# A change to a kernel

A Trainium2 kernel in raw Bass. Each change is traced through the code before it is run; then its result is given, and at the end why.

## The inputs

The reference program's inputs, by name, type and shape:

~~~text
x: float32 [2, 512, 128]
ctx_1024: float32 [2, 154, 128]
mask_BxS2_bf1: bool [2, 154]
L0_xattn_gm: float32 [128]
L0_xattn_bm: float32 [128]
L0_xattn_gl: float32 [128]
L0_xattn_bl: float32 [128]
L0_xattn_Wq: float32 [128, 1024]
L0_xattn_Wk: float32 [128, 1024]
L0_xattn_Wv: float32 [128, 1024]
L0_xattn_Wo: float32 [1024, 128]
L0_ffn_gate_w: float32 [16, 128]
L0_ffn_gate_bias: float32 [16]
L0_ffn_w1: float32 [16, 64, 128]
L0_ffn_w2: float32 [16, 128, 64]
L0_ffn_w3: float32 [16, 64, 128]
L0_ffn_ws1: float32 [64, 128]
L0_ffn_ws2: float32 [128, 64]
L0_ffn_ws3: float32 [64, 128]
~~~

## The kernel

This version passes the check below. Parts that the changes do not touch are left out, as marked.

~~~python
from contextlib import ExitStack
import concourse.bass as bass
from concourse import mybir
F32 = mybir.dt.float32
F32R = mybir.dt.float32r
BF16 = mybir.dt.bfloat16
U8 = mybir.dt.uint8
ACT = mybir.ActivationFunctionType
ALU = mybir.AluOpType
AX = mybir.AxisListType
P = 128
B, S, D = 2, 512, 128
CTX = 154
HEADS, DH = 16, 64
PAIRS = HEADS // 2
UNITS = B * PAIRS
SCALE = DH ** -0.5
EPS = 1e-5
QT = S // P
REM = CTX - P
RW = 32
MAIN = P + S
KEYS = MAIN + RW
HALF = KEYS // 2
KT = 1 + MAIN // P
KEY_AT = [0] + [RW + P * t for t in range(KT - 1)]
C_LAT = RW + P
E_N, INTER = 16, 64
GROUPS, TOPK_GROUPS, TOPK = 4, 2, 4
GE = E_N // GROUPS
CH = E_N * INTER // P
W13 = (E_N + 1) * INTER
CHUNKS = [(0, c) for c in range(CH + 1)] + [(1, CH)] + [(1, c) for c in range(CH)]
NCH = CH + 1
BIG = 1e30
STU = KT
LAST_SUMS = 2
COMB_AT = 10
def build(nc, ctx, xt, xT, cx, mask, maskT, lngb, wqkv, wo, gate_w, gate_b, w1, w3, w2, ws2, ident, sel, own, out):
    def sb(name, shape, dt=F32):
        return ctx.enter_context(nc.sbuf_tensor(name, shape, dt))
    def sem(name):
        return ctx.enter_context(nc.semaphore(name))
    x_tok = sb("x_tok", [P, B * QT, D])
    c_tok = sb("c_tok", [P, B, 2, D])
    acc = sb("acc", [P, B, S])
    gb = sb("gb", [P, 4])
    mrow_u8 = sb("mrow_u8", [P, B, CTX], U8)
    mcol_u8 = sb("mcol_u8", [P, 2, B], U8)
    valid = sb("valid", [P, B, RW + P])
    lat0 = sb("lat0", [P, B, RW + P])
    kbias = sb("kbias", [P, 2, B])
    idf = sb("idf", [P, P])
    ones = sb("ones", [P, DH])
    eps = sb("eps", [P, 1])
    warm = sb("warm", [P, 1])
    stats = sb("stats", [P, B, 6, 6])
    mv = sb("mv", [P, B, 6, 2])
# ... lines 59 to 67 left out
    QH = [sb(f"QH{u}", [P, S], F32R) for u in range(2)]
    QL = [sb(f"QL{u}", [P, S], F32R) for u in range(2)]
    KH = [sb(f"KH{u}", [P, KEYS], F32R) for u in range(2)]
    KL = [sb(f"KL{u}", [P, KEYS], F32R) for u in range(2)]
    QR = sb("QR", [P, S], F32R)
    KR = sb("KR", [P, P], F32R)
    V = [sb(f"V{u}", [P, KT, P]) for u in range(2)]
    nm2 = sb("nm2", [P, QT, 2, 2])
    nmw = sb("nmw", [P, QT, 2, DH])
    PR = [sb(f"PR{u}", [P, KT, 2, S]) for u in range(2)]
    SUM = [sb(f"SUM{u}", [P, 2, S]) for u in range(2)]
# ... lines 79 to 83 left out
    gbias = sb("gbias", [P, E_N])
    w1s = sb("w1s", [P, W13])
    w3s = sb("w3s", [P, W13])
    w13_hi = sb("w13_hi", [P, 2, W13], F32R)
    w13_lo = sb("w13_lo", [P, 2, W13], F32R)
# ... lines 89 to 109 left out
    comb_rows = nc.dram_tensor("comb_rows", [B, E_N, S], F32, kind="Internal").ap()
    sil = [sb(f"sil{u}", [P, S]) for u in range(2)]
    hT = [sb(f"hT{u}", [P, S]) for u in range(3)]
    def pb(name, banks):
        return ctx.enter_context(nc.psum_tensor(name, [P, banks * 512], F32))
    psX = [pb(f"psX{a}", 2) for a in range(2)]
    psS = [pb(f"psS{a}", 2) for a in range(2)]
    left = [t[:, 0:512] for t in psX]
    right = [t[:, 512:1024] for t in psX]
    ld_x, ld_c, ld_s, ld_w, ld_f = (sem(n) for n in ("ld_x", "ld_c", "ld_s", "ld_w", "ld_f"))
    ld_qk, ld_v, ld_wo, ld_x1, ld_m, ld_mT = (sem(n) for n in ("ld_qk", "ld_v", "ld_wo", "ld_x1", "ld_m", "ld_mT"))
    mask_ready, rsd_ready, pool_normed, comb_out, comb_stored = (
        sem(n) for n in ("mask_ready", "rsd_ready", "pool_normed", "comb_out", "comb_stored"))
    cb_loaded = [sem(f"cb_loaded{c}") for c in range(CH)]
    bias_ready, con_normed = sem("bias_ready"), sem("con_normed")
    kv_high, kv_low, wq_high, wq_low = (sem(n) for n in ("kv_high", "kv_low", "wq_high", "wq_low"))
    ld_w13, w13_high, w13_low, x2_low = (sem(n) for n in ("ld_w13", "w13_high", "w13_low", "x2_low"))
    var_ready, sd_ready, pre_pe, pre_pool = sem("var_ready"), sem("sd_ready"), sem("pre_pe"), sem("pre_pool")
    rows_normed, kv_ready = sem("rows_normed"), sem("kv_ready")
    k_done, q_done, v_done = sem("k_done"), sem("q_done"), sem("v_done")
    sm_done, mrow_done, st_done, pv_done = sem("sm_done"), sem("mrow_done"), sem("st_done"), sem("pv_done")
    den_turned, den_inv, joined = sem("den_turned"), sem("den_inv"), sem("joined")
    den_done, wo_done = sem("den_done"), sem("wo_done")
    rows_out, q_hi, k_hi, v_out, exp_done = (sem(n) for n in ("rows_out", "q_hi", "k_hi", "v_out", "exp_done"))
    q_lo, k_lo, max_done, rden_done, on_done, acc_done = (
        sem(n) for n in ("q_lo", "k_lo", "max_done", "rden_done", "on_done", "acc_done"))
# ... lines 136 to 142 left out
    def turn_bank(b):
        return left[0] if b == 0 else psS[1][:, 512:1024]
    def sum_bank(b):
        return psS[1][:, 0:512] if b == 0 else psS[0][:, 0:512]
    def up_bank(g, k):
        return (left, right)[g % 2][k]
    key_halves = psS[0][:, :].rearrange("p (a n) -> p a n", a=2)[:, :, 0:HALF]
    def routed(g):
        return g - sum(c == CH for _, c in CHUNKS[:g])
    def kept(g):
        b, c = CHUNKS[g]
        return b == 1 and c < CH
    h_kept = [t[:, h, :] for t in SUM for h in range(2)] + [t[:, S * k:S * k + S] for t in (w1s, w3s) for k in range(2)]
    def h_tile(g):
        return h_kept[CHUNKS[g][1]] if kept(g) else hT[g % 3][:, :]
    def den_bank(u):
        return psS[0][:, 0:512] if isinstance(u, int) and u == UNITS - 1 else right[1]
    def value_bank(u):
        return psS[1][:, 0:512] if isinstance(u, int) and u == UNITS - 1 else left[1]
    def out_bank(u):
        return {UNITS - 2: right[1], UNITS - 1: psS[1][:, 512:1024]}.get(u, right[0]) if isinstance(u, int) else right[0]
    def back_bank(b):
        return right[0] if b == 0 else psS[1][:, 512:1024]
# ... lines 166 to 168 left out
    PREP_POOL = 3 + 2 + 2
    POOL_DONE = PREP_POOL + 3 + 2
    TOK = B * QT
    @block.sync
    def _(sp):
# ... lines 174 to 183 left out
        sp.dma_start(mcol_u8[0:REM, 1, :], maskT[P:CTX, :]).then_inc(ld_mT, 16)
        sp.dma_start(w1s[:, :], w1).then_inc(ld_w13, 16)
        sp.dma_start(w3s[:, :], w3).then_inc(ld_w13, 16)
        sp.dma_start(wop[:, :], wo[0]).then_inc(ld_wo, 16)
        sp.dma_start(acc[:, :, :], xT.rearrange("d (b s) -> d b s", b=B)).then_inc(ld_w, 16)
# ... lines 189 to 192 left out
        def load_qk(u):
            if u == 1:
                sp.wait_ge(k_done, 1)
            else:
                sp.wait_ge(wq_low, u - 1)
            sp.dma_start(wqk[:, :, :], wqkv[u % PAIRS][:, 0:2, :]).then_inc(ld_qk, 16)
        def load_v(u):
            sp.wait_ge(v_done, u)
            sp.dma_start(wv[:, :], wqkv[u % PAIRS][:, 2, :]).then_inc(ld_v, 16)
        def load_wo(u):
            sp.wait_ge(wo_done, u)
            sp.dma_start(wop[:, :], wo[u % PAIRS]).then_inc(ld_wo, 16)
        load_qk(1)
        for u in range(UNITS):
            if u + 2 < UNITS:
                load_qk(u + 2)
            if u + 1 < UNITS:
                load_v(u + 1)
            if u >= 2:
                load_wo(u - 1)
        load_wo(UNITS - 1)
        for b in range(B):
            sp.wait_ge(comb_out, b + 1)
# ... lines 216 to 226 left out
    def _(pool):
        nc.gpsimd.memset(eps[:, :], EPS).then_inc(pre_pool, 1)
        nc.gpsimd.memset(c_tok[0:RW, :, 1, :], 0.0).then_inc(pre_pool, 1)
        nc.gpsimd.memset(mcol_u8[:, :, :], 0).then_inc(pre_pool, 1)
        nc.gpsimd.memset(low4[:, :, :], 1.0).then_inc(pre_pool, 1)
# ... lines 232 to 236 left out
        nc.gpsimd.memset(again[:, :, 0:1], 0.0).then_inc(pre_pool, 1)
        nc.gpsimd.affine_select(out=low4[:, :, :], in_=low4[:, :, :], compare_op=ALU.is_gt, fill=0.0, base=0,
                                pattern=[[1, GROUPS], [-1, GROUPS]], channel_multiplier=0).then_inc(pre_pool, 1)
        pool.wait_ge(pre_pool, PREP_POOL + 3)
        for h in range(2):
            nc.gpsimd.memset(KR[DH * h:DH * h + 1, :].bitcast(F32), 1.0).then_inc(pre_pool, 1)
        pool.wait_ge(pre_pool, POOL_DONE)
        pool.wait_ge(ld_m, 16)
        nc.gpsimd.tensor_copy(valid[:, :, RW:], mrow_u8[:, :, 0:P]).then_inc(mask_ready, 1)
        nc.gpsimd.tensor_copy(valid[:, :, 0:REM], mrow_u8[:, :, P:]).then_inc(mask_ready, 1)
        nc.gpsimd.memset(valid[:, :, REM:RW], 0.0).then_inc(mask_ready, 1)
        pool.wait_ge(mask_ready, 3)
        nc.gpsimd.tensor_scalar(lat0[:, :, :], valid[:, :, :], -1.0, 1.0, ALU.mult, ALU.add).then_inc(mask_ready, 1)
        pool.wait_ge(ld_mT, 16 * 2)
        nc.gpsimd.tensor_scalar(kbias[:, :, :], mcol_u8[:, :, :], -1.0, BIG, ALU.add, ALU.mult).then_inc(bias_ready, 1)
        for level in range(2):
            pool.wait_ge(rsd_ready, level + 1)
            for src, rows, k in lat[1]:
                nc.gpsimd.tensor_scalar(src, src, mv[0:rows, 1, k, 0:1], sd[0:rows, 1, k:k + 1],
                                        ALU.subtract, ALU.mult).then_inc(pool_normed, 1)
        def weights_low(u):
            pool.wait_ge(wq_high, u)
            nc.gpsimd.tensor_tensor(wq_lo[:, :, :], wqk[:, :, :], wq_hi[:, :, :].bitcast(F32), ALU.subtract)\
                .then_inc(wq_low, 1)
        def inputs_low(b):
            pool.wait_ge(kv_high, b + 1)
            nc.gpsimd.tensor_tensor(kv_lo[:, b, :], kvT[:, b, :], kv_hi[:, b, :].bitcast(F32), ALU.subtract)\
                .then_inc(kv_low, 1)
        def sums(u, par, split=True, tiles=KT):
            s, pr = SUM[par], PR[par]
            if split:
                weights_low(u + 2)
            pool.wait_ge(exp_done, u * STU + 2)
            nc.gpsimd.tensor_tensor(s[:, :, :], pr[:, 0], pr[:, 1], ALU.add).then_inc(sum_step if tiles > 2 else sum_done, 1)
            for t in range(2, tiles):
                pool.wait_ge(exp_done, u * STU + t + 1)
                pool.wait_ge(sum_step, u * (KT - 2) + t - 1)
                nc.gpsimd.tensor_tensor(s[:, :, :], s[:, :, :], pr[:, t], ALU.add)\
                    .then_inc(sum_step if t < tiles - 1 else sum_done, 1)
        inputs_low(0)
        weights_low(1)
        for k, w in enumerate((w1s, w3s)):
            pool.wait_ge(w13_high, k + 1)
            nc.gpsimd.tensor_tensor(w13_lo[:, k, :], w[:, :], w13_hi[:, k, :].bitcast(F32), ALU.subtract)\
                .then_inc(w13_low, 1)
        sums(0, 0)
        inputs_low(1)
        sums(1, 1)
        with pool.Fori(1, PAIRS - 1) as i:
            sums(2 * i, 0)
            sums(2 * i + 1, 1)
        sums(UNITS - 2, 0, split=False)
        pool.wait_ge(comb_done, 1)
        sums(UNITS - 1, 1, split=False, tiles=LAST_SUMS)
    @block.scalar
    def _(act):
        act.wait_ge(pre_pool, 1)
        nc.scalar.activation(warm[:, :], eps[:, :], ACT.Sqrt)
        act.dma_start(idf[:, :], ident).then_inc(ld_s, 16)
        act.dma_start(gb[:, :], lngb).then_inc(ld_s, 16)
        def deviations(b, k0, k1, count):
            act.wait_ge(var_ready, count)
            nc.scalar.activation(sd[:, b, k0:k1], mv[:, b, k0:k1, 1], ACT.Sqrt, bias=eps[:, 0:1]).then_inc(sd_ready, 1)
# ... lines 300 to 303 left out
        deviations(1, 0, QT + 2, 4)
        def q_high(u, nb):
            act.wait_ge(q_done, u + 1)
            nc.scalar.activation(QH[nb][:, :], left[0], ACT.Copy).then_inc(q_hi, 1)
        def k_high(u, nb):
            act.wait_ge(k_done, u + 1)
            nc.scalar.activation(KH[nb][:, :].rearrange("p (a n) -> p a n", a=2), key_halves, ACT.Copy).then_inc(k_hi, 1)
        def v_copy(u, par):
            act.wait_ge(v_done, u + 1)
            nc.scalar.activation(V[par][:, :, :].rearrange("p k n -> p (k n)"), psS[1][:, 0:KT * P], ACT.Copy).then_inc(v_out, 1)
        def exp_tile(u, par, b, n):
            act.wait_ge(st_done, u * STU + n + 1)
            bias = {0: dict(bias=kbias[:, 1, b:b + 1]), 1: dict(bias=kbias[:, 0, b:b + 1])}.get(n, {})
            nc.scalar.activation(PR[par][:, n, :, :].rearrange("p h s -> p (h s)"), psS[n % 2][:, :], ACT.Exp, scale=SCALE, **bias)\
                .then_inc(exp_done, 1)
        def rows(u):
            act.wait_ge(mrow_done, u + 1)
            nc.scalar.activation(QR[:, :], right[1], ACT.Copy).then_inc(rows_out, 1)
        def unit(u, par, b, split=True):
            other = 1 - par
            k_high(u + 1, other)
            v_copy(u, par)
            q_high(u + 1, other)
            rows(u)
            if split:
                weights_high(u + 2)
            for n in range(KT):
                exp_tile(u, par, b, n)
        def token_deviations(b):
            act.wait_ge(x2_stats, b + 1)
            nc.scalar.activation(sd[:, b, 0:QT], mv[:, b, 0:QT, 1], ACT.Sqrt, bias=eps[:, 0:1]).then_inc(x2_sd, 1)
        def tokens_back(b):
            act.wait_ge(x2_back, b + 1)
            nc.scalar.activation(x2T[:, b, :], back_bank(b)[:, 0:S], ACT.Copy).then_inc(x2_ready, 1)
            nc.scalar.activation(x2_hi[:, b, :], back_bank(b)[:, 0:S], ACT.Copy).then_inc(x2_high, 1)
        def gate_exp(b):
            act.wait_ge(gate_logits, b + 1)
            nc.scalar.activation(sc[:, :, :].rearrange("p t e -> p (t e)"), turn_bank(b)[:, 0:QT * E_N], ACT.Exp,
                                 scale=-1.0).then_inc(scores_done, 1)
        def comb_copy(b):
            act.wait_ge(comb_turned, b + 1)
            nc.scalar.activation(combT[b][:, :], back_bank(b)[0:E_N, 0:S], ACT.Copy).then_inc(comb_out, 1)
        def inputs_high(b):
            act.wait_ge(kv_ready, 2 * b + 2)
            nc.scalar.activation(kv_hi[:, b, :], kvT[:, b, :], ACT.Copy).then_inc(kv_high, 1)
        def weights_high(u):
            act.wait_ge(ld_qk, 16 * (u + 1))
            nc.scalar.activation(wq_hi[:, :, :], wqk[:, :, :], ACT.Copy).then_inc(wq_high, 1)
        q_high(0, 0)
        k_high(0, 0)
        inputs_high(0)
        deviations(1, 0, QT, 5)
        weights_high(1)
        act.wait_ge(bias_ready, 1)
        nc.scalar.activation(warm[:, :], kbias[:, 0, 0:1], ACT.Exp)
        act.wait_ge(ld_w13, 32)
        for k, w in enumerate((w1s, w3s)):
            nc.scalar.activation(w13_hi[:, k, :], w[:, :], ACT.Copy).then_inc(w13_high, 1)
        unit(0, 0, 0)
        inputs_high(1)
        unit(1, 1, 0)
        with act.Fori(1, PAIRS // 2) as i:
            unit(2 * i, 0, 0)
            unit(2 * i + 1, 1, 0)
        with act.Fori(PAIRS // 2, PAIRS - 1) as i:
            unit(2 * i, 0, 1)
            unit(2 * i + 1, 1, 1)
        unit(UNITS - 2, 0, 1, split=False)
        v_copy(UNITS - 1, 1)
        rows(UNITS - 1)
        token_deviations(0)
        tokens_back(0)
        gate_exp(0)
        for n in range(STU):
            exp_tile(UNITS - 1, 1, 1, n)
        comb_copy(0)
        def silu(g):
            c = CHUNKS[g][1]
            rows = P if c < CH else INTER
            act.wait_ge(up_done, g + 1)
            if g >= 2:
                if kept(g - 2):
                    act.wait_ge(h_part, routed(g - 2) + 1)
                else:
                    act.wait_ge(h_done, g - 1)
            nc.scalar.activation(sil[g % 2][0:rows, :], up_bank(g, 0)[0:rows, :],
                                 ACT.Silu).then_inc(sil_done, 1)
        for g in range(len(CHUNKS)):
            silu(g)
            if g == 4:
                token_deviations(1)
            elif g == 6:
                tokens_back(1)
            elif g == 7:
                gate_exp(1)
            elif g == COMB_AT:
                comb_copy(1)
    @block.vector
    def _(dve):
        link = [0]
        link_sem = sem("dve_link")
        def linked(ins):
            link[0] += 1
            ins.then_inc(link_sem, 1)
            dve.wait_ge(link_sem, link[0])
        linked(nc.vector.memset(mv[:, :, :, :], 1.0))
        def stats_of(b, tiles):
            for src, rows, k in tiles:
                last = nc.vector.bn_stats(stats[0:rows, b, k, :], src)
            linked(last)
            for src, rows, k in tiles:
                last = nc.vector.bn_aggr(mv[0:rows, b, k, :], stats[0:rows, b, k, :])
            return last
        def deviations_inverted(b, k0, k1, count):
            dve.wait_ge(sd_ready, count)
            return nc.vector.reciprocal(sd[:, b, k0:k1], sd[:, b, k0:k1])
        def centred(b, tiles):
            for src, rows, k in tiles:
                last = nc.vector.tensor_scalar(src, src, mv[0:rows, b, k, 0:1], sd[0:rows, b, k:k + 1],
                                               ALU.subtract, ALU.mult)
            return last
        def latents_turned(b, src):
            nc.vector.tensor_scalar(kvT[:, b, C_LAT:C_LAT + S], src, gb[:, 2:3], gb[:, 3:4], ALU.mult, ALU.add)\
                .then_inc(kv_ready, 1)
        def context_turned(b, src):
            cT = kvT[:, b, 0:C_LAT]
            linked(nc.vector.tensor_scalar(cT, src, gb[:, 0:1], gb[:, 1:2], ALU.mult, ALU.add))
            nc.vector.tensor_scalar(lat0[:, b, :], lat0[:, b, :], kvT[:, b, C_LAT:C_LAT + 1], None, ALU.mult)
            linked(nc.vector.tensor_tensor(cT, cT, valid[:, b, :], ALU.mult))
            nc.vector.tensor_tensor(cT, cT, lat0[:, b, :], ALU.add).then_inc(kv_ready, 1)
        dve.wait_ge(ld_x, 16)
        stats_of(0, lat[0]).then_inc(var_ready, 1)
# ... lines 436 to 446 left out
        dve.wait_ge(ld_s, 32)
        dve.wait_ge(pre_pe, 2)
        latents_turned(0, left[0])
        deviations_inverted(1, 0, QT + 2, 4).then_inc(rsd_ready, 1)
        dve.wait_ge(mask_ready, 4)
        dve.wait_ge(kv_ready, 1)
        dve.wait_ge(rsd_ready, 1)
        context_turned(0, psS[1][:, 0:RW + P])
        centred(1, con[1]).then_inc(con_normed, 1)
        def q_low(u, nb):
            dve.wait_ge(q_hi, u + 1)
            nc.vector.tensor_tensor(QL[nb][:, :], left[0], QH[nb][:, :].bitcast(F32), ALU.subtract).then_inc(q_lo, 1)
        def k_low(u, nb):
            dve.wait_ge(k_hi, u + 1)
            high = KH[nb][:, :].rearrange("p (a n) -> p a n", a=2).bitcast(F32)
            nc.vector.tensor_tensor(KL[nb][:, :].rearrange("p (a n) -> p a n", a=2), key_halves, high, ALU.subtract)\
                .then_inc(k_lo, 1)
        def invert(u):
            dve.wait_ge(den_done, u + 1)
            nc.vector.transpose(dturn[:, :], den_bank(u)).then_inc(den_turned, 1)
            dve.wait_ge(den_turned, u + 1)
            nc.vector.reciprocal(dinv[:, :], dturn[:, :].rearrange("p (j a) -> p j a", a=32)[:, :, 0]).then_inc(den_inv, 1)
            dve.wait_ge(den_inv, u + 1)
            nc.vector.transpose(rden[:, :].rearrange("p (j a) -> p j a", a=32),
                                dinv[:, :].unsqueeze(2).broadcast_to([P, S // 32, 32])).then_inc(rden_done, 1)
        def norm_out(u):
            dve.wait_ge(rden_done, u + 1)
            dve.wait_ge(pv_done, u + 1)
            nc.vector.tensor_tensor(on[:, :], value_bank(u), rden[:, :], ALU.mult).then_inc(on_done, 1)
        def maxima(u, ns, joint=True):
            if joint:
                dve.wait_ge(joined, u)
            for n in ns:
                dve.wait_ge(sm_done, u * 2 * QT + n + 1)
                nc.vector.tensor_reduce(nm2[:, n // 2, n % 2, :], psX[n % 2][:, :].rearrange("p (h n) -> p h n", h=2)[:, :, 0:HALF],
                                        AX.X, ALU.max, negate=True).then_inc(max_done, 1)
        def join(u):
            dve.wait_ge(max_done, (u + 1) * 2 * QT)
            if not isinstance(u, int) or u > 0:
                dve.wait_ge(mrow_done, u)
            nc.vector.tensor_tensor(nmw[:, :, :, 0], nm2[:, :, 0, :], nm2[:, :, 1, :], ALU.min).then_inc(joined, 1)
        def add_out(u, b):
            dve.wait_ge(wo_done, u + 1)
            nc.vector.tensor_tensor(acc[:, b, :], acc[:, b, :], out_bank(u), ALU.add).then_inc(acc_done, 1)
        def unit(u, par, pb=None, prev=True):
            other = 1 - par
            k_low(u + 1, other)
            q_low(u + 1, other)
            if pb is not None:
                add_out(u - 2, pb)
            if prev:
                invert(u - 1)
                norm_out(u - 1)
            else:
                dve.wait_ge(pre_pe, 3)
                latents_turned(1, left[1])
                dve.wait_ge(pre_pe, 4)
                dve.wait_ge(kv_ready, 3)
                context_turned(1, right[0][:, 0:RW + P])
            maxima(u + 1, range(2 * QT))
            join(u + 1)
        def token_stats(b):
            dve.wait_ge(x2_turned, b + 1)
            stats_of(b, turned_tiles(b)).then_inc(x2_stats, 1)
        def turned_tiles(b):
            return [(turn_bank(b)[:, P * t:P * t + P], P, t) for t in range(QT)]
        def token_norm(b):
            dve.wait_ge(x2_sd, b + 1)
            linked(nc.vector.reciprocal(sd[:, b, 0:QT], sd[:, b, 0:QT]))
            for src, rows, k in turned_tiles(b):
                last = nc.vector.tensor_scalar(x2n[:, k, :], src, mv[:, b, k, 0:1], sd[:, b, k:k + 1],
                                               ALU.subtract, ALU.mult)
            last.then_inc(x2_normed, 1)
        q_low(0, 0)
        k_low(0, 0)
        dve.wait_ge(pool_normed, QT)
        stats_of(1, lat[1]).then_inc(var_ready, 1)
        maxima(0, range(2), joint=False)
        deviations_inverted(1, 0, QT, 5).then_inc(rsd_ready, 1)
        maxima(0, range(2, 2 * QT), joint=False)
        dve.wait_ge(pre_pool, POOL_DONE)
        join(0)
        dve.wait_ge(ld_w, 16)
        unit(0, 0, prev=False)
        unit(1, 1)
        with dve.Fori(1, PAIRS // 2 + 1) as i:
            unit(2 * i, 0, 0)
            unit(2 * i + 1, 1, 0)
        with dve.Fori(PAIRS // 2 + 1, PAIRS - 1) as i:
            unit(2 * i, 0, 1)
            unit(2 * i + 1, 1, 1)
        unit(UNITS - 2, 0, 1)
        def gate_groups(b):
            dve.wait_ge(scores_done, b + 1)
            linked(nc.vector.tensor_scalar(sc[:, :, :], sc[:, :, :], 1.0, None, ALU.add))
            linked(nc.vector.reciprocal(sc[:, :, :], sc[:, :, :]))
            linked(nc.vector.tensor_tensor(sm_[:, :, :], sc[:, :, :], gbias[:, :].unsqueeze(1).broadcast_to([P, QT, E_N]),
                                           ALU.add))
            sg = sm_[:, :, :].rearrange("p t (g e) -> p t g e", g=GROUPS)
            linked(nc.vector.tensor_reduce(gmx[:, :, :], sg, AX.X, ALU.max))
            other = gmx[:, :, :].unsqueeze(2).broadcast_to([P, QT, GROUPS, GROUPS])
            mine = gmx[:, :, :].unsqueeze(3).broadcast_to([P, QT, GROUPS, GROUPS])
            nc.vector.tensor_tensor(cmp_g[:, :, :, :], other, mine, ALU.is_gt)
            linked(nc.vector.tensor_tensor(eq_g[:, :, :, :], other, mine, ALU.is_equal))
            low = low4[:, :, :].unsqueeze(1).broadcast_to([P, QT, GROUPS, GROUPS])
            linked(nc.vector.tensor_tensor(eq_g[:, :, :, :], eq_g[:, :, :, :], low, ALU.mult))
            linked(nc.vector.tensor_tensor(cmp_g[:, :, :, :], cmp_g[:, :, :, :], eq_g[:, :, :, :], ALU.add))
            linked(nc.vector.tensor_reduce(keep[:, :, :], cmp_g[:, :, :, :], AX.X, ALU.add))
            linked(nc.vector.tensor_scalar(keep[:, :, :], keep[:, :, :], float(TOPK_GROUPS), None, ALU.is_lt))
            kb = keep[:, :, :].unsqueeze(3).broadcast_to([P, QT, GROUPS, GE])
            linked(nc.vector.tensor_tensor(sg, sg, kb, ALU.mult))
            linked(nc.vector.tensor_scalar(keep[:, :, :], keep[:, :, :], -1.0, BIG, ALU.add, ALU.mult))
            linked(nc.vector.tensor_tensor(sg, sg, kb, ALU.add))
        def gate_experts():
            for t in range(QT):
                last = nc.vector.max(top8[:, t, :], sm_[:, t, :])
            linked(last)
            fourth = top8[:, :, TOPK - 1:TOPK].broadcast_to([P, QT, E_N])
            nc.vector.tensor_tensor(more[:, :, :], sm_[:, :, :], fourth, ALU.is_gt)
            linked(nc.vector.tensor_tensor(same[:, :, :], sm_[:, :, :], fourth, ALU.is_equal))
            nc.vector.tensor_reduce(above[:, :, :], more[:, :, :], AX.X, ALU.add)
            linked(nc.vector.tensor_tensor_scan(nth[:, :, :].rearrange("p t e -> p (t e)"),
                                                again[:, :, :].rearrange("p t e -> p (t e)"),
                                                same[:, :, :].rearrange("p t e -> p (t e)"), 0.0, ALU.mult, ALU.add))
            linked(nc.vector.tensor_tensor(nth[:, :, :], nth[:, :, :], above[:, :, :].broadcast_to([P, QT, E_N]), ALU.add))
            linked(nc.vector.tensor_scalar(nth[:, :, :], nth[:, :, :], float(TOPK), None, ALU.is_le))
            linked(nc.vector.tensor_tensor(same[:, :, :], same[:, :, :], nth[:, :, :], ALU.mult))
            linked(nc.vector.tensor_tensor(more[:, :, :], more[:, :, :], same[:, :, :], ALU.add))
            nc.vector.tensor_tensor(comb[:, :, :], sc[:, :, :], more[:, :, :], ALU.mult).then_inc(comb_done, 1)
        def tokens_low(b):
            dve.wait_ge(x2_high, b + 1)
            nc.vector.tensor_tensor(x2_lo[:, b, :], x2T[:, b, :], x2_hi[:, b, :].bitcast(F32), ALU.subtract)\
                .then_inc(x2_low, 1)
        def hidden(g):
            b, c = CHUNKS[g]
            rows = P if c < CH else INTER
            if g >= 3 and not kept(g):
                dve.wait_ge(y_done, g - 2)
            h3 = up_bank(g, 1)[0:rows, :]
            h = h_tile(g)[0:rows, :]
            if c == CH:
                dve.wait_ge(sil_done, g + 1)
                nc.vector.tensor_tensor(h, sil[g % 2][0:rows, :], h3, ALU.mult).then_inc(h_done, 1)
                return
            if kept(g):
                dve.wait_ge(sil_done, g + 1)
                nc.vector.tensor_tensor(h, sil[g % 2][:, :], h3, ALU.mult).then_inc(h_part, 1)
                return
            dve.wait_ge(up_done, g + 1)
            dve.wait_ge(cb_loaded[c], 32 * (b + 1))
            dve.wait_ge(exp_done, UNITS * STU)
            if g > 0:
                dve.wait_ge(h_done, g)
            nc.vector.tensor_tensor(psS[0][:, 512:1024], h3, cb[b][:, c, :], ALU.mult).then_inc(h_part, 1)
            dve.wait_ge(h_part, routed(g) + 1)
            dve.wait_ge(sil_done, g + 1)
            nc.vector.tensor_tensor(h, sil[g % 2][:, :], psS[0][:, 512:1024], ALU.mult).then_inc(h_done, 1)
        def weighted(g):
            b, c = CHUNKS[g]
            h = h_tile(g)
            dve.wait_ge(h_part, routed(g) + 1)
            dve.wait_ge(cb_loaded[c], 32 * (b + 1))
            nc.vector.tensor_tensor(h, h, cb[b][:, c, :], ALU.mult).then_inc(h_done, 1)
        def result(b):
            dve.wait_ge(y_done, (b + 1) * NCH)
            nc.vector.tensor_tensor(acc[:, b, :], acc[:, b, :], sum_bank(b), ALU.add).then_inc(res_done, 1)
        token_stats(0)
        add_out(UNITS - 3, 1)
        token_norm(0)
        invert(UNITS - 2)
        norm_out(UNITS - 2)
        tokens_low(0)
        dve.wait_ge(ld_f, 16 * 4)
        gate_groups(0)
        gate_experts()
        invert(UNITS - 1)
        add_out(UNITS - 2, 1)
        for g in range(len(CHUNKS)):
            hidden(g)
            if g == 1:
                norm_out(UNITS - 1)
            elif g == 2:
                add_out(UNITS - 1, 1)
            elif g == 3:
                token_stats(1)
            elif g == 4:
                token_norm(1)
            elif g == 6:
                tokens_low(1)
            elif g == 7:
                gate_groups(1)
            elif g == 8:
                gate_experts()
            elif g == 12:
                result(0)
        for g in range(NCH + 1, len(CHUNKS)):
            weighted(g)
        result(1)
    @block.tensor
    def _(pe):
        def turn(b):
            for t in range(QT):
                last = nc.tensor.transpose(turn_bank(b)[:, P * t:P * t + P], acc[:, b, P * t:P * t + P], idf[:, :])
            last.then_inc(x2_turned, 1)
        def turn_back(b):
            pe.wait_ge(x2_normed, b + 1)
            for t in range(QT):
                last = nc.tensor.transpose(back_bank(b)[:, P * t:P * t + P], x2n[:, t, :], idf[:, :])
            last.then_inc(x2_back, 1)
        def gate(b):
            pe.wait_ge(ld_f, 16 * 4)
            pe.wait_ge(x2_ready if b == 0 else x2_high, b + 1)
            for t in range(QT):
                last = nc.tensor.matmul(turn_bank(b)[:, E_N * t:E_N * t + E_N], x2T[:, b, P * t:P * t + P], gw[:, :],
                                        start=True, stop=True)
            last.then_inc(gate_logits, 1)
        def turn_comb(b):
            pe.wait_ge(comb_done, b + 1)
            for t in range(QT):
                last = nc.tensor.transpose(back_bank(b)[0:E_N, P * t:P * t + P], comb[:, t, :], idf[:, :])
            last.then_inc(comb_turned, 1)
        def turn_latents(b, dst):
            for t in range(QT):
                last = nc.tensor.transpose(dst[:, P * t:P * t + P], x_tok[:, QT * b + t, :], idf[:, :])
            last.then_inc(pre_pe, 1)
        def turn_context(b, dst):
            nc.tensor.transpose(dst[:, 0:RW], c_tok[0:RW, b, 1, :], idf[0:RW, 0:RW])
            nc.tensor.transpose(dst[:, RW:RW + P], c_tok[:, b, 0, :], idf[:, :]).then_inc(pre_pe, 1)
        def up(g):
            b, c = CHUNKS[g]
            rows = P if c < CH else INTER
            if g >= 2:
                if CHUNKS[g - 2][1] < CH:
                    pe.wait_ge(sil_done, g - 1)
                    pe.wait_ge(h_part, routed(g - 2) + 1)
                else:
                    pe.wait_ge(h_done, g - 1)
            if g % NCH == 0:
                pe.wait_ge(x2_low, b + 1)
                pe.wait_ge(w13_low, 2)
            for k in range(2):
                dst, cols = up_bank(g, k)[0:rows, :], slice(P * c, P * c + rows)
                nc.tensor.matmul(dst, w13_hi[:, k, cols], x2_hi[:, b, :], start=True, stop=False)
                nc.tensor.matmul(dst, w13_hi[:, k, cols], x2_lo[:, b, :], start=False, stop=False)
                last = nc.tensor.matmul(dst, w13_lo[:, k, cols], x2_hi[:, b, :], start=False, stop=True)
            last.then_inc(up_done, 1)
        def down(g):
            b, c = CHUNKS[g]
            rows = P if c < CH else INTER
            first, last = g % NCH == 0, g % NCH == NCH - 1
            pe.wait_ge(h_done, g + 1)
            if g == 0:
                pe.wait_ge(on_done, UNITS)
            nc.tensor.matmul(sum_bank(b), w2s[0:rows, c, :], h_tile(g)[0:rows, :], start=first, stop=last)\
                .then_inc(y_done, 1)
        def parts_product(dst, k, x_hi, x_lo):
            nc.tensor.matmul(dst, wq_hi[:, k, :], x_hi, start=True, stop=False)
            nc.tensor.matmul(dst, wq_hi[:, k, :], x_lo, start=False, stop=False)
            return nc.tensor.matmul(dst, wq_lo[:, k, :], x_hi, start=False, stop=True)
        def project_k(b):
            for a in range(2):
                cols = slice(HALF * a, HALF * a + HALF)
                last = parts_product(key_halves[:, a, :], 1, kv_hi[:, b, cols], kv_lo[:, b, cols])
            last.then_inc(k_done, 1)
        def project_q(b):
            lat_cols = slice(C_LAT, C_LAT + S)
            parts_product(left[0], 0, kv_hi[:, b, lat_cols], kv_lo[:, b, lat_cols]).then_inc(q_done, 1)
        def project_v(u, b):
            pe.wait_ge(ld_v, 16 * (u + 1))
            for t, at in enumerate(KEY_AT):
                last = nc.tensor.matmul(psS[1][:, P * t:P * t + P], kvT[:, b, at:at + P], wv[:, :], start=True, stop=True)
            last.then_inc(v_done, 1)
        def max_scores(u, par, n):
            t, a = divmod(n, 2)
            for h in range(2):
                r = slice(DH * h, DH * h + DH)
                last = nc.tensor.matmul(psX[n % 2][:, 512 * h:512 * h + HALF], QH[par][r, P * t:P * t + P],
                                        KH[par][r, HALF * a:HALF * a + HALF], start=True, stop=True)
            last.then_inc(sm_done, 1)
        def next_max(u, par, ns):
            for n in ns:
                pe.wait_ge(max_done, u * 2 * QT + n - 1)
                max_scores(u, par, n)
        def max_rows(u):
            pe.wait_ge(joined, u + 1)
            for t in range(QT):
                last = nc.tensor.transpose(right[1][:, P * t:P * t + P], nmw[:, t, :, :].rearrange("p h d -> p (h d)"), idf[:, :])
            last.then_inc(mrow_done, 1)
        def score_tile(u, par, n):
            if n >= 2:
                pe.wait_ge(exp_done, u * STU + n - 1)
            cols = slice(KEY_AT[n], KEY_AT[n] + P)
            parts = [(KH[par][:, cols], QH[par]), (KH[par][:, cols], QL[par]), (KL[par][:, cols], QH[par]), (KR[:, :], QR)]
            for j, (k, q) in enumerate(parts):
                for h in range(2):
                    r = slice(DH * h, DH * h + DH)
                    last = nc.tensor.matmul(psS[n % 2][:, 512 * h:512 * h + S], k[r, :], q[r, :], start=j == 0,
                                            stop=j == len(parts) - 1)
            last.then_inc(st_done, 1)
        def weigh_values(u, par, js):
            for j in js:
                pe.wait_ge(exp_done, u * STU + j + 1)
                for h in range(2):
                    cols = slice(DH * h, DH * h + DH)
                    last = nc.tensor.matmul(value_bank(u)[cols, :], V[par][:, j, cols], PR[par][:, j, h, :], start=j == 0,
                                            stop=j == KT - 1)
                if j == KT - 1:
                    last.then_inc(pv_done, 1)
        def denominators(u, par):
            pe.wait_ge(rows_out, u + 2)
            pe.wait_ge(sum_done, u + 1)
            for h in range(2):
                last = nc.tensor.matmul(den_bank(u)[DH * h:DH * h + DH, :], ones[:, :], SUM[par][:, h, :], start=True, stop=True)
            last.then_inc(den_done, 1)
        def last_denominators(u, par):
            pe.wait_ge(exp_done, u * STU + STU)
            for t in range(LAST_SUMS, KT):
                for h in range(2):
                    nc.tensor.matmul(den_bank(u)[DH * h:DH * h + DH, :], ones[:, :], PR[par][:, t, h, :], start=t == LAST_SUMS,
                                     stop=False)
            pe.wait_ge(sum_done, u + 1)
            for h in range(2):
                last = nc.tensor.matmul(den_bank(u)[DH * h:DH * h + DH, :], ones[:, :], SUM[par][:, h, :], start=False, stop=True)
            last.then_inc(den_done, 1)
        def project_out(u):
            pe.wait_ge(ld_wo, 16 * (u + 1))
            pe.wait_ge(on_done, u + 1)
            nc.tensor.matmul(out_bank(u), wop[:, :], on[:, :], start=True, stop=True).then_inc(wo_done, 1)
        FIRST_J, LAST_J = range(KT - 1), range(KT - 1, KT)
        def unit(u, par, nb, vb, prev=True, prev_out=True):
            other = 1 - par
            pe.wait_ge(wq_low, u + 1)
            if prev:
                pe.wait_ge(exp_done, u * STU - 1)
            project_k(nb)
            if prev:
                pe.wait_ge(exp_done, u * STU)
            project_v(u, vb)
            pe.wait_ge(max_done, u * 2 * QT + 2 * QT - 1)
            project_q(nb)
            if prev_out:
                project_out(u - 2)
            max_rows(u)
            if prev:
                weigh_values(u - 1, other, FIRST_J)
                denominators(u - 1, other)
                weigh_values(u - 1, other, LAST_J)
            else:
                pe.wait_ge(pool_normed, 2 * QT)
                turn_latents(1, left[1])
                pe.wait_ge(con_normed, 1)
                turn_context(1, right[0])
                pe.wait_ge(kv_ready, 4)
            pe.wait_ge(q_lo, u + 2)
            if prev_out:
                pe.wait_ge(acc_done, u - 1)
            max_scores(u + 1, other, 0)
            pe.wait_ge(k_lo, u + 2)
            pe.wait_ge(rows_out, u + 1)
            score_tile(u, par, 0)
            pe.wait_ge(v_out, u + 1)
            score_tile(u, par, 1)
            if prev:
                pe.wait_ge(on_done, u)
            max_scores(u + 1, other, 1)
            score_tile(u, par, 2)
            next_max(u + 1, other, (2, 3))
            score_tile(u, par, 3)
            next_max(u + 1, other, (4,))
            score_tile(u, par, 4)
            next_max(u + 1, other, (5,))
            score_tile(u, par, 5)
            next_max(u + 1, other, (6, 7))
        def last_unit():
            u, par = UNITS - 1, 1
            pe.wait_ge(exp_done, u * STU)
            project_v(u, 1)
            pe.wait_ge(max_done, u * 2 * QT + 2 * QT - 1)
            turn(0)
            project_out(u - 2)
            max_rows(u)
            weigh_values(u - 1, 0, FIRST_J)
            denominators(u - 1, 0)
            weigh_values(u - 1, 0, LAST_J)
            pe.wait_ge(acc_done, u - 1)
            turn_back(0)
            pe.wait_ge(rows_out, u + 1)
            score_tile(u, par, 0)
            pe.wait_ge(v_out, u + 1)
            score_tile(u, par, 1)
            gate(0)
            for n in range(2, KT):
                score_tile(u, par, n)
            project_out(u - 1)
            pe.wait_ge(scores_done, 1)
            up(0)
            turn_comb(0)
            last_denominators(u, par)
            pe.wait_ge(comb_out, 1)
            pe.wait_ge(acc_done, u)
            up(1)
            weigh_values(u, par, range(KT))
        pe.wait_ge(ld_s, 16 * 2)
        pe.wait_ge(rows_normed, 1)
        turn_context(0, psS[1])
        pe.wait_ge(rows_normed, 2)
        turn_latents(0, left[0])
        pe.wait_ge(kv_ready, 1)
        pe.wait_ge(ld_qk, 16)
        nc.tensor.matmul(left[0], wqk[:, 0, :], kvT[:, 0, C_LAT:C_LAT + S], start=True, stop=True).then_inc(q_done, 1)
        pe.wait_ge(kv_ready, 2)
        for a in range(2):
            last = nc.tensor.matmul(key_halves[:, a, :], wqk[:, 1, :], kvT[:, 0, HALF * a:HALF * a + HALF], start=True, stop=True)
        last.then_inc(k_done, 1)
        pe.wait_ge(q_lo, 1)
        pe.wait_ge(k_hi, 1)
        max_scores(0, 0, 0)
        max_scores(0, 0, 1)
        next_max(0, 0, range(2, 2 * QT))
        pe.wait_ge(kv_low, 1)
        pe.wait_ge(k_lo, 1)
        pe.wait_ge(pre_pool, POOL_DONE)
        unit(0, 0, 0, 0, prev=False, prev_out=False)
        unit(1, 1, 0, 0, prev_out=False)
        with pe.Fori(1, PAIRS // 2 - 1) as i:
            unit(2 * i, 0, 0, 0)
            unit(2 * i + 1, 1, 0, 0)
        unit(PAIRS - 2, 0, 0, 0)
        pe.wait_ge(kv_ready, 4)
        pe.wait_ge(kv_low, 2)
        unit(PAIRS - 1, 1, 1, 0)
        with pe.Fori(PAIRS // 2, PAIRS - 1) as i:
            unit(2 * i, 0, 1, 1)
            unit(2 * i + 1, 1, 1, 1)
        unit(UNITS - 2, 0, 1, 1)
        last_unit()
        for g in range(2, len(CHUNKS)):
            up(g)
            if g == 6:
                turn_back(1)
            elif g == 7:
                gate(1)
            if g < NCH + 3:
                down(g - 2)
            if g == 2:
                project_out(UNITS - 1)
            elif g == 3:
                pe.wait_ge(acc_done, UNITS)
                turn(1)
            elif g == COMB_AT:
                turn_comb(1)
        for g in range(NCH + 1, len(CHUNKS)):
            down(g)
def kernel(x, ctx_1024, mask_BxS2_bf1, L0_xattn_gm, L0_xattn_bm, L0_xattn_gl, L0_xattn_bl, L0_xattn_Wq, L0_xattn_Wk,
           L0_xattn_Wv, L0_xattn_Wo, L0_ffn_gate_w, L0_ffn_gate_bias, L0_ffn_w1, L0_ffn_w2, L0_ffn_w3, L0_ffn_ws1,
           L0_ffn_ws2, L0_ffn_ws3):
    import concourse.bacc as bacc
    import numpy as np
    from concourse.bass_utils import run_bass_kernel_spmd
    a = np.asarray
    xt = a(x).reshape(B * S, D)
    def by_pair(w):
        return a(w).reshape(D, PAIRS, P)
    own = np.zeros((4, 2, KEYS), np.float32)
    own[0:2, 0], own[2:4, 1] = 1.0, 1.0
    sel = np.zeros((RW + E_N, CH * P), np.float32)
    for part in range(2):
        for e in range(E_N):
            sel[RW * part + e, e * INTER:(e + 1) * INTER] = 1.0
    arrays = {
        "xt": xt,
        "xT": xt.T,
        "cx": a(ctx_1024),
        "mask": a(mask_BxS2_bf1).view(np.uint8),
        "maskT": a(mask_BxS2_bf1).view(np.uint8).T,
        "lngb": np.stack([a(L0_xattn_gm), a(L0_xattn_bm), a(L0_xattn_gl), a(L0_xattn_bl)], axis=1),
        "wqkv": np.stack([by_pair(L0_xattn_Wq), by_pair(L0_xattn_Wk), by_pair(L0_xattn_Wv)], axis=2).transpose(1, 0, 2, 3),
        "wo": a(L0_xattn_Wo).reshape(PAIRS, P, D),
        "gate_w": a(L0_ffn_gate_w).T,
        "gate_b": a(L0_ffn_gate_bias),
        "w1": np.concatenate([a(L0_ffn_w1).transpose(2, 0, 1).reshape(D, E_N * INTER), a(L0_ffn_ws1).T], axis=1),
        "w3": np.concatenate([a(L0_ffn_w3).transpose(2, 0, 1).reshape(D, E_N * INTER), a(L0_ffn_ws3).T], axis=1),
        "w2": a(L0_ffn_w2).transpose(0, 2, 1).reshape(E_N * INTER, D),
        "ws2": a(L0_ffn_ws2).T,
        "ident": np.eye(P, dtype=np.float32),
        "sel": sel,
        "own": own,
    }
    arrays = {"in_" + k: np.ascontiguousarray(v) for k, v in arrays.items()}
    nc = bacc.Bacc("TRN2", target_bir_lowering=False, num_devices=1)
    aps = [nc.dram_tensor(k, v.shape, mybir.dt.from_np(v.dtype), kind="ExternalInput").ap() for k, v in arrays.items()]
    out = nc.dram_tensor("out_T", (D, B * S), F32, kind="ExternalOutput").ap()
    with ExitStack() as ctx:
        build(nc, ctx, *aps, out)
    got = run_bass_kernel_spmd(nc, [arrays], core_ids=[0]).results[0]["out_T"]
    return np.ascontiguousarray(got.T).reshape(B, S, D)
~~~

## The check

Each version is built for the chip and then run in the instruction-level simulator with its race detector on. The run must end, and the outputs must be finite and agree with the reference within bounds. A version can fail by a data race, a semaphore race, a deadlock, NaN or inf, wrong values, a read of memory that it has not written, or a refusal by the build. The simulator fills memory that was never written with NaN and refuses most reads of bytes that still belong to an earlier tile.

## Change 1, to the kernel above

~~~diff
--- before.py
+++ after.py
@@ -34,8 +34,9 @@
 NCH = CH + 1
 BIG = 1e30
 STU = KT
-LAST_SUMS = 2
+LAST_SUMS = 4
 COMB_AT = 10
+WEIGH_AT = 14
 def build(nc, ctx, xt, xT, cx, mask, maskT, lngb, wqkv, wo, gate_w, gate_b, w1, w3, w2, ws2, ident, sel, own, out):
     def sb(name, shape, dt=F32):
         return ctx.enter_context(nc.sbuf_tensor(name, shape, dt))
@@ -249,7 +250,7 @@
         nc.gpsimd.tensor_scalar(lat0[:, :, :], valid[:, :, :], -1.0, 1.0, ALU.mult, ALU.add).then_inc(mask_ready, 1)
         pool.wait_ge(ld_mT, 16 * 2)
         nc.gpsimd.tensor_scalar(kbias[:, :, :], mcol_u8[:, :, :], -1.0, BIG, ALU.add, ALU.mult).then_inc(bias_ready, 1)
-        for level in range(2):
+        def latents_normed(level):
             pool.wait_ge(rsd_ready, level + 1)
             for src, rows, k in lat[1]:
                 nc.gpsimd.tensor_scalar(src, src, mv[0:rows, 1, k, 0:1], sd[0:rows, 1, k:k + 1],
@@ -273,15 +274,19 @@
                 pool.wait_ge(sum_step, u * (KT - 2) + t - 1)
                 nc.gpsimd.tensor_tensor(s[:, :, :], s[:, :, :], pr[:, t], ALU.add)\
                     .then_inc(sum_step if t < tiles - 1 else sum_done, 1)
-        inputs_low(0)
-        weights_low(1)
-        for k, w in enumerate((w1s, w3s)):
+        def expert_weights_low(k, w):
             pool.wait_ge(w13_high, k + 1)
             nc.gpsimd.tensor_tensor(w13_lo[:, k, :], w[:, :], w13_hi[:, k, :].bitcast(F32), ALU.subtract)\
                 .then_inc(w13_low, 1)
+        latents_normed(0)
+        inputs_low(0)
+        weights_low(1)
+        latents_normed(1)
         sums(0, 0)
+        expert_weights_low(0, w1s)
+        sums(1, 1)
+        expert_weights_low(1, w3s)
         inputs_low(1)
-        sums(1, 1)
         with pool.Fori(1, PAIRS - 1) as i:
             sums(2 * i, 0)
             sums(2 * i + 1, 1)
@@ -352,16 +357,16 @@
         q_high(0, 0)
         k_high(0, 0)
         inputs_high(0)
+        weights_high(1)
         deviations(1, 0, QT, 5)
-        weights_high(1)
         act.wait_ge(bias_ready, 1)
         nc.scalar.activation(warm[:, :], kbias[:, 0, 0:1], ACT.Exp)
+        unit(0, 0, 0)
         act.wait_ge(ld_w13, 32)
         for k, w in enumerate((w1s, w3s)):
             nc.scalar.activation(w13_hi[:, k, :], w[:, :], ACT.Copy).then_inc(w13_high, 1)
-        unit(0, 0, 0)
+        unit(1, 1, 0)
         inputs_high(1)
-        unit(1, 1, 0)
         with act.Fori(1, PAIRS // 2) as i:
             unit(2 * i, 0, 0)
             unit(2 * i + 1, 1, 0)
@@ -372,9 +377,12 @@
         v_copy(UNITS - 1, 1)
         rows(UNITS - 1)
         token_deviations(0)
+        nc.scalar.activation(warm[:, :], kbias[:, 0, 0:1], ACT.Exp)
         tokens_back(0)
+        for n in range(2):
+            exp_tile(UNITS - 1, 1, 1, n)
         gate_exp(0)
-        for n in range(STU):
+        for n in range(2, STU):
             exp_tile(UNITS - 1, 1, 1, n)
         comb_copy(0)
         def silu(g):
@@ -494,15 +502,16 @@
             q_low(u + 1, other)
             if pb is not None:
                 add_out(u - 2, pb)
+            elif prev:
+                dve.wait_ge(pre_pe, 4)
+                dve.wait_ge(kv_ready, 3)
+                context_turned(1, right[0][:, 0:RW + P])
             if prev:
                 invert(u - 1)
                 norm_out(u - 1)
             else:
                 dve.wait_ge(pre_pe, 3)
                 latents_turned(1, left[1])
-                dve.wait_ge(pre_pe, 4)
-                dve.wait_ge(kv_ready, 3)
-                context_turned(1, right[0][:, 0:RW + P])
             maxima(u + 1, range(2 * QT))
             join(u + 1)
         def token_stats(b):
@@ -518,9 +527,9 @@
                                                ALU.subtract, ALU.mult)
             last.then_inc(x2_normed, 1)
         q_low(0, 0)
-        k_low(0, 0)
         dve.wait_ge(pool_normed, QT)
         stats_of(1, lat[1]).then_inc(var_ready, 1)
+        k_low(0, 0)
         maxima(0, range(2), joint=False)
         deviations_inverted(1, 0, QT, 5).then_inc(rsd_ready, 1)
         maxima(0, range(2, 2 * QT), joint=False)
@@ -619,8 +628,8 @@
         dve.wait_ge(ld_f, 16 * 4)
         gate_groups(0)
         gate_experts()
+        add_out(UNITS - 2, 1)
         invert(UNITS - 1)
-        add_out(UNITS - 2, 1)
         for g in range(len(CHUNKS)):
             hidden(g)
             if g == 1:
@@ -639,7 +648,9 @@
                 gate_experts()
             elif g == 12:
                 result(0)
-        for g in range(NCH + 1, len(CHUNKS)):
+            elif g >= WEIGH_AT:
+                weighted(g - WEIGH_AT + NCH + 1)
+        for g in range(len(CHUNKS) - WEIGH_AT + NCH + 1, len(CHUNKS)):
             weighted(g)
         result(1)
     @block.tensor
@@ -773,33 +784,32 @@
             pe.wait_ge(on_done, u + 1)
             nc.tensor.matmul(out_bank(u), wop[:, :], on[:, :], start=True, stop=True).then_inc(wo_done, 1)
         FIRST_J, LAST_J = range(KT - 1), range(KT - 1, KT)
-        def unit(u, par, nb, vb, prev=True, prev_out=True):
+        def unit(u, par, nb, vb, prev_out=True):
             other = 1 - par
             pe.wait_ge(wq_low, u + 1)
-            if prev:
-                pe.wait_ge(exp_done, u * STU - 1)
+            pe.wait_ge(exp_done, u * STU - 1)
             project_k(nb)
-            if prev:
-                pe.wait_ge(exp_done, u * STU)
+            pe.wait_ge(exp_done, u * STU)
             project_v(u, vb)
             pe.wait_ge(max_done, u * 2 * QT + 2 * QT - 1)
             project_q(nb)
             if prev_out:
                 project_out(u - 2)
-            max_rows(u)
-            if prev:
-                weigh_values(u - 1, other, FIRST_J)
-                denominators(u - 1, other)
-                weigh_values(u - 1, other, LAST_J)
             else:
-                pe.wait_ge(pool_normed, 2 * QT)
-                turn_latents(1, left[1])
                 pe.wait_ge(con_normed, 1)
                 turn_context(1, right[0])
-                pe.wait_ge(kv_ready, 4)
+            max_rows(u)
+            weigh_values(u - 1, other, FIRST_J)
+            denominators(u - 1, other)
+            weigh_values(u - 1, other, LAST_J)
+            score_tiles(u, par, prev_out=prev_out)
+        def score_tiles(u, par, prev=True, prev_out=True):
+            other = 1 - par
             pe.wait_ge(q_lo, u + 2)
             if prev_out:
                 pe.wait_ge(acc_done, u - 1)
+            elif prev:
+                pe.wait_ge(kv_ready, 4)
             max_scores(u + 1, other, 0)
             pe.wait_ge(k_lo, u + 2)
             pe.wait_ge(rows_out, u + 1)
@@ -808,6 +818,8 @@
             score_tile(u, par, 1)
             if prev:
                 pe.wait_ge(on_done, u)
+            else:
+                pe.wait_ge(kv_ready, 3)
             max_scores(u + 1, other, 1)
             score_tile(u, par, 2)
             next_max(u + 1, other, (2, 3))
@@ -819,11 +831,11 @@
             next_max(u + 1, other, (6, 7))
         def last_unit():
             u, par = UNITS - 1, 1
-            pe.wait_ge(exp_done, u * STU)
-            project_v(u, 1)
             pe.wait_ge(max_done, u * 2 * QT + 2 * QT - 1)
             turn(0)
             project_out(u - 2)
+            pe.wait_ge(exp_done, u * STU)
+            project_v(u, 1)
             max_rows(u)
             weigh_values(u - 1, 0, FIRST_J)
             denominators(u - 1, 0)
@@ -841,11 +853,12 @@
             pe.wait_ge(scores_done, 1)
             up(0)
             turn_comb(0)
-            last_denominators(u, par)
+            pe.wait_ge(exp_done, u * STU + STU)
+            weigh_values(u, par, range(KT))
             pe.wait_ge(comb_out, 1)
             pe.wait_ge(acc_done, u)
             up(1)
-            weigh_values(u, par, range(KT))
+            last_denominators(u, par)
         pe.wait_ge(ld_s, 16 * 2)
         pe.wait_ge(rows_normed, 1)
         turn_context(0, psS[1])
@@ -862,11 +875,21 @@
         pe.wait_ge(k_hi, 1)
         max_scores(0, 0, 0)
         max_scores(0, 0, 1)
-        next_max(0, 0, range(2, 2 * QT))
+        project_v(0, 0)
+        next_max(0, 0, (2, 3))
         pe.wait_ge(kv_low, 1)
         pe.wait_ge(k_lo, 1)
+        pe.wait_ge(wq_low, 1)
+        project_k(0)
+        next_max(0, 0, range(4, 2 * QT))
+        pe.wait_ge(max_done, 2 * QT - 1)
+        project_q(0)
+        pe.wait_ge(pool_normed, 2 * QT)
+        pe.wait_ge(max_done, 2 * QT)
+        turn_latents(1, left[1])
         pe.wait_ge(pre_pool, POOL_DONE)
-        unit(0, 0, 0, 0, prev=False, prev_out=False)
+        max_rows(0)
+        score_tiles(0, 0, prev=False, prev_out=False)
         unit(1, 1, 0, 0, prev_out=False)
         with pe.Fori(1, PAIRS // 2 - 1) as i:
             unit(2 * i, 0, 0, 0)
@@ -895,7 +918,9 @@
                 turn(1)
             elif g == COMB_AT:
                 turn_comb(1)
-        for g in range(NCH + 1, len(CHUNKS)):
+            elif g > WEIGH_AT:
+                down(g - WEIGH_AT + NCH)
+        for g in range(len(CHUNKS) - WEIGH_AT + NCH, len(CHUNKS)):
             down(g)
 def kernel(x, ctx_1024, mask_BxS2_bf1, L0_xattn_gm, L0_xattn_bm, L0_xattn_gl, L0_xattn_bl, L0_xattn_Wq, L0_xattn_Wk,
            L0_xattn_Wv, L0_xattn_Wo, L0_ffn_gate_w, L0_ffn_gate_bias, L0_ffn_w1, L0_ffn_w2, L0_ffn_w3, L0_ffn_ws1,
~~~

### Trace

1. The diff, in order.
 - `LAST_SUMS` 2 to 4; new `WEIGH_AT = 14`.
 - Pool: `latents_normed(level)` and `expert_weights_low(k, w)` become functions; `w13_low` work moves after `sums(0, 0)` and `sums(1, 1)`, `inputs_low(1)` after both.
 - ACT: `weights_high(1)` before `deviations(1, 0, QT, 5)`; `w13_hi` copies after `unit(0)`; `inputs_high(1)` after `unit(1)`; another `warm` Exp; two last-unit exp tiles before `gate_exp(0)`.
 - DVE: `context_turned(1)` moves to `unit(1)`; `k_low(0)` after `stats_of`; `add_out(UNITS - 2)` before `invert(UNITS - 1)`; `weighted` interleaved from g=14.
 - PE: unit 0 is unrolled into the prologue, `score_tiles` is split out, `project_v(15)` moves, `weigh_values(15)` and `last_denominators` trade places around `up(1)`, `down` is interleaved from g=15.

2. Counts for `LAST_SUMS = 4`. KT = 1 + 640/128 = 6. A full unit gives `sum_step` 4 increments and `sum_done` one. For u=15 the first add raises `sum_step` to 61; t=2 waits 60+1=61 and raises it to 62; t=3 waits 62 and raises `sum_done` to 16. `last_denominators` covers t=4,5 with `start=t == LAST_SUMS`, then SUM with tiles 0 to 3. All six tiles are counted once, and the two halves lie in different quadrants.

3. Pool prologue: can the new order lock? `latents_normed(0)` needs `rsd_ready` 1, given early by DVE. `inputs_low(0)` needs `kv_high` 1 from ACT after `k_high(0)`. `weights_low(1)` needs `wq_high` 1; ACT there waits `ld_qk` 32, loaded after `k_done` 1. None needs normalisation level 1. `latents_normed(1)` needs `rsd_ready` 2: DVE `stats_of` (after `pool_normed` 4), ACT `deviations(…, 5)`, then DVE inversion after maxima 0 and 1. Those maxima need `q_lo` 1 and `k_hi` 1 only. No cycle. The statistics read x_tok before `var_ready` 5, so level 1 cannot overwrite it early.

4. PE prologue, bank by bank. `project_v(0, 0)` writes both banks of psS[1], which held `turn_context(0, psS[1])`; its reader `context_turned(0)` gives `kv_ready` 2, waited before the K matmul. `project_k(0)` overwrites `key_halves` after `k_hi` 1 and `k_lo` 1, so both readers are done. It reads wq_lo after `wq_low` 1 and kv_lo after `kv_low` 1.
 `project_q(0)` writes left[0] after `pe.wait_ge(max_done, 2 * QT - 1)`, 7, so n=6 in psX[0] is read. `turn_latents(1, left[1])` waits `max_done` 8, closing n=7, and `pool_normed` 8. `max_rows(0)` uses right[1] after `joined` 1, and `pre_pool` is awaited.

5. Could PE starve in that prologue? It sits at `wq_low` 1 after maxima tiles 2 and 3 are issued; Pool reaches it without PE (step 3). Tiles 4 to 7 need DVE maxima, whose `deviations_inverted` needs ACT sd_ready 5; ACT has only `weights_high(1)` ahead. That path is open.
 Then ACT `unit(0)` needs `k_done` 2, `v_done` 1, `q_done` 2 and `mrow_done` 1, all already issued. `weights_high(2)` overwrites wq_hi after `q_high(1)` saw `q_done` 2, so `project_q(0)` is done reading; Pool's wq_lo write follows `wq_high` 2.

6. `score_tiles(0, …)`: `q_lo` 2 frees left[0]; since DVE issues `k_low(1)` first, KH[1] is complete too. Tile 0 writes psS[0] after `k_lo` 2; tile 1 writes psS[1] after `v_out` 1. `max_scores(1, 1, 1)` writes psX[1]: right[1] is closed by `rows_out` 1 and left[1] by the new `pe.wait_ge(kv_ready, 3)`, given by `latents_turned(1, left[1])`.

7. Unit 1. `pre_pe` counts context 0, latents 0, latents 1, context 1 as 1 to 4. PE writes `turn_context(1, right[0])` after `max_done` 15, which is n=6 of unit 1, last reader of psX[0]. DVE `unit(1)` performs `k_low(2)`, `q_low(2)`, then waits `pre_pe` 4. `k_low(2)` and `q_low(2)` need PE projections issued earlier in PE `unit(1)`. No lock. `max_scores(2, …, 0)` overwrites right[0] only after `kv_ready` 4. `weigh_values(0)` writes left[1] after `joined` 2, hence after `max_done` 16.

8. The w13 and batch-1 inputs. ACT copies w1s and w3s after `unit(0)` and Pool follows `sums(0)`; PE `up(0)` still waits `w13_low` 2. `weights_low(3)` now queues behind `expert_weights_low(0)`, which needs only ACT work before `unit(1)`. `inputs_low(1)` waits `kv_high` 2, given after ACT `unit(1)`; PE waits `kv_low` 2 before `unit(PAIRS - 1)`. ACT unit 1 needs nothing from it.

9. Last unit, start. `turn(0)` and `project_out(13)` use left[0] and right[0] after `max_done` 127; `project_v(15)` still waits `exp_done` 90 before psS[1]. ACT: `tokens_back(0)` lets PE score 0 and 1, then `gate(0)`. PE issues both score tiles before `gate(0)`, so the two early exp tiles cannot wait on `gate_exp(0)`. Score tile 2 waits `exp_done` 91, met by the first. The added `warm` Exp reads kbias, complete since `bias_ready`.

10. Last unit, end. Is there a cycle through `acc_done` 15, awaited before `up(1)` and now before `last_denominators`? DVE does `add_out(14)` ahead of `invert(15)`, needing `wo_done` 15 from `project_out(14)`, already issued. So `up(1)` proceeds, then `den_done` 16 releases `invert(15)`. Had DVE kept its old order this would hang; the swap closes it.
 Banks: `weigh_values(15)` uses psS[1] first half after all exps; denominators use psS[0] first half; DVE `hidden(0)` writes psS[0] second half. `down(0)` reuses the value bank after `on_done` 16. `up(1)` covers right[0] after `comb_out` 1 and right[1] after `add_out(14)`.

11. Interleaved tail. CHUNKS has 18 entries, NCH=9, kept g=10 to 17. DVE: g=14..17 runs `weighted(10..13)`; the remaining range is 14..17. `h_done` is 10 after `hidden(9)`, then 11 to 18 in order. PE: g=15,16,17 gives `down(10..12)`, then 13..17. `down(10)` waits `h_done` 11, from DVE after `hidden(14)`, which needs `up(14)` only.
 `weighted(10)` waits `cb_loaded[0]` 64, which rests on `comb_out` 2: ACT gives it after `silu(10)`, from PE `turn_comb(1)` at g=10. Neither waits on a weighted tile. `h_part` at `weighted(10)` needs 9; `hidden(14)` is the 13th.

12. Do tiles get overwritten early? h_kept spans SUM, w1s and w3s. The first write into SUM[1], `hidden(12)`, needs `sil_done` 13, hence `up(12)`. TensorE matmuls complete in program order by the Trainium skill's TensorE page, so `last_denominators` has finished. w1s and w3s are past their Pool readers by `w13_low` 2. The SP lines storing and reloading comb are left out; the printed waits suffice for what moved.

13. No fault remains. The riskiest new access is `max_scores(1, 1, 1)` over left[1] holding the turned latents, closed by `pe.wait_ge(kv_ready, 3)`; next is the `up(1)` order, closed by the DVE swap. The forecast is a pass, with residual doubt over the omitted buffer lines.

Verdict before the run: it passes the check (chance of passing: 88 in 100).

### Result

The version passed the check. It also gave the right result on a Trainium2 chip.

## Why change 1 passed

A near version failed with a data race:

~~~text
PsumBankConflict: PSUM bank conflict (core 0): PE WRITE(psS1) and the earlier Activation READ(psS1) both use PSUM bank 6, partitions 0-31, and nothing orders them: the earlier instruction is Activation instruction #193 and engine PE is only synchronized with Activation instructions through #191.
Prior Instruction I-699 : ACT Activation wait:S[st_done]>=96 out=[dt.float32@PR1_set+5120:[[6144, 128], [1, 1024]]] in=[dt.float32@psS1_set:[[1024, 128], [1, 1024]], 0, 0.125, 0] func=ActivationFunctionType.Exp  update:S[exp_done]++1
[cut]
~~~

From that version to this one:

~~~diff
--- before.py
+++ after.py
@@ -854,4 +854,5 @@
             up(0)
             turn_comb(0)
+            pe.wait_ge(exp_done, u * STU + STU)
             weigh_values(u, par, range(KT))
             pe.wait_ge(comb_out, 1)
~~~

The most fragile place is `weigh_values(u, par, range(KT))` for u=15. Its output, `value_bank(15)`, is `psS[1][:, 0:512]`, half of the buffer that exp tiles 1, 3 and 5 read. Inside the loop, j=0 waits only for `exp_done` 91. The strongest earlier wait on PE is in `score_tile` 5, 90+5-1=94, which covers exp tiles 0 to 3.

Exp tile 5 is therefore unordered with the first write unless `pe.wait_ge(exp_done, u * STU + STU)`, 96, stands before it. In the kernel before the change, the first line of `last_denominators` supplied that wait, because the denominators came first. The change moves the denominators behind `up(1)`, so the wait is written again ahead of the values.

The near version lacks that one line. Its message names PE WRITE(psS1) in bank 6 against the Activation that waits `st_done` 96: 15*6+5+1, exp tile 5. PE is synchronized through #191 and the reader is #193, which fits tiles 3 and 5.

The deciding rule is in the message and in the Trainium skill's PSUM page: two engines on one bank and quadrant must be ordered, whatever the addresses. The near version on a chip: not run.

The trace in hindsight. The outcome is right. Step 10 decided it with "uses psS[1] first half after all exps", but quoted no line, and step 13 ranked another access as riskiest.

Step 9 is false at "`tokens_back(0)` lets PE score 0 and 1": those tiles wait for `rows_out` 16 and `v_out` 16, both given before `tokens_back(0)`; only `gate(0)` waits for `x2_ready`. Step 11 is false at "needs `up(14)` only": `hidden(14)` waits for `sil_done` 15, and `silu(14)` also waits for `h_part` 11.

Steps 11 and 12 touch left-out SP lines for the comb store and reload; the pass, in the simulator and in a chip run giving right values, leaves no sign of a fault there.

To carry over. When a matmul block is moved ahead of another whose first line is a wait, check whether the moved block relied on that wait to free its PSUM bank; the loop's own waits may cover only the operands it reads.
